# A change to a kernel

A Trainium2 kernel in raw Bass. Each change is traced through the code before it is run; then its result is given, and at the end why.

## The inputs

From the reference program:

~~~python
kernel_name = 'mk_adaln_ffn_d2_seqx_r8_36c87a'
~~~

The reference program's inputs, by name, type and shape:

~~~text
x: float32 [128, 32, 256]
itok_B_0_7: int32 [128]
L0_cond_weights: float32 [8, 32, 32]
L0_ffn_Wg: float32 [256, 4]
L0_ffn_bg: float32 [4]
L0_ffn_W1: float32 [4, 256, 1024]
L0_ffn_W2: float32 [4, 1024, 256]
L1_cond_Wg: float32 [256, 1024]
L1_cond_Wu: float32 [256, 1024]
L1_cond_Wd: float32 [1024, 256]
L1_cond_Ag: float32 [8, 256, 16]
L1_cond_Bg: float32 [8, 16, 1024]
L1_cond_Au: float32 [8, 256, 16]
L1_cond_Bu: float32 [8, 16, 1024]
L1_cond_Ad: float32 [8, 1024, 16]
L1_cond_Bd: float32 [8, 16, 256]
L1_ffn_weight: float32 [256, 256]
L1_ffn_scale_weight: float32 [256]
L1_ffn_bias: float32 [256]
~~~

## The kernel

This version passes the check below. Parts that the changes do not touch are left out, as marked.

~~~python
import concourse.bass as bass
from concourse import mybir
from contextlib import ExitStack
import numpy as np
P = 128
TOK, D, HID = 4096, 256, 1024
G = TOK // P
E, CAP = 4, 1024
Q = CAP // P
KD, KH = D // P, HID // P
BT = 512
GB = BT // P
NB0, NB1 = E * CAP // BT, TOK // BT
NAD = 8
C = 6
SB = BT // 32
# ... lines 17 to 43 left out
def adaln_moe_lora(nc, A, outT):
# ... lines 45 to 48 left out
    x1_rows = nc.dram_tensor("x1_rows", (TOK + P, D), f32).ap()
    b_rows = nc.dram_tensor("b_rows", (2 * P, ROWB), f32).ap()
    ctx = ExitStack()
    with ctx:
# ... lines 53 to 60 left out
        def sem(name):
            return ctx.enter_context(nc.semaphore(name))
        def packed(name, widths, dt):
            t, at, views = sb(name, [P, sum(widths.values())], dt), 0, {}
# ... lines 65 to 71 left out
        ident, iota, before, restart = vf["ident"], vf2["iota"], vf2["before"], vf2["restart"]
# ... lines 73 to 78 left out
        ident_r = sb("ident_r", [P, P], f32r)
        warm = sb("warm", [P, 1], f32)
        adapter_mask, sample_at = before, vi["sample"]
# ... lines 82 to 115 left out
        w1, w2 = two("w1", [P, KD, HID]), two("w2", [P, KH, D])
        w1_raw, w2_raw = sb("w1_raw", [P, KD, HID], f32), sb("w2_raw", [P, KH, D], f32)
# ... lines 118 to 127 left out
        xs = [two(f"xs{i}", [P, KD, BT]) for i in range(2)]
        hid = [two(f"hid{i}", [P, BT]) for i in range(4)]
        hf = [sb(f"hf{i}", [P, BT], f32) for i in range(2)]
# ... lines 131 to 154 left out
        goes_is, sample_id = sb("goes_is", [P, P], bf16), sb("sample_id", [P, P], bf16)
# ... lines 156 to 183 left out
        x1_sb = [sb(f"x1_sb{i}", [P, GB, D], f32) for i in range(2)]
# ... lines 185 to 195 left out
        bank = [ctx.enter_context(nc.psum_tensor(f"bank{i}", [P, BT], f32)) for i in range(8)]
        def y_at(b, q):
            if b == NB0 - 1:
                return bank[4 + q][:, 0:D]
            return bank[2 + 2 * (b % 2) + q // 2][:, (q % 2) * D:(q % 2 + 1) * D]
        pack_in, pack2_in = sem("pack_in"), sem("pack2_in")
        xT_in = [sem(f"xT_in{i}") for i in range(8)]
        x_in = [sem(f"x_in{i}") for i in range(8)]
        fold_w_in, raw0_in, raw1_in = sem("fold_w_in"), sem("raw0_in"), sem("raw1_in")
        flat_out = [sem(f"flat_out{i}") for i in range(4)]
        x1_init, spare_out = sem("x1_init"), sem("spare_out")
        zeroed = sem("zeroed")
        z_mm, z_ev, z_tr, z_in = sem("z_mm"), sem("z_ev"), sem("z_tr"), sem("z_in")
        mix_rows, mixed = sem("mix_rows"), sem("mixed")
        logit_mm, logit_ev, logit_tr = sem("logit_mm"), sem("logit_ev"), sem("logit_tr")
        fold_in, item_mm, item_ev = sem("fold_in"), sem("item_mm"), sem("item_ev")
        ident_in = sem("ident_in")
        hi0, lo0 = sem("hi0"), sem("lo0")
        hi1, lo1 = sem("hi1"), sem("lo1")
        hi1_late, lo1_late = sem("hi1_late"), sem("lo1_late")
        chain = sem("chain")
        asked, counted = sem("asked"), sem("counted")
        ranks_in, ranked = sem("ranks_in"), sem("ranked")
        prob_in, vals_own, vals_in = sem("prob_in"), sem("vals_own"), sem("vals_in")
        route_in, route_mm, route_out = sem("route_in"), sem("route_mm"), sem("route_out")
        gathered, scattered = [sem(f"gathered{i}") for i in range(GB)], sem("scattered")
        up0, gelu0, hi_0, hid0, down0 = sem("up0"), sem("gelu0"), sem("hi_0"), sem("hid0"), sem("down0")
        xsT, xs_hi, xs_lo = sem("xsT"), sem("xs_hi"), sem("xs_lo")
# ... lines 224 to 229 stand in the diff
                                                         sem("phi1"), sem("hid1"), sem("down1"))
        v_mm, v_ev, v_hi, v_lo = sem("v_mm"), sem("v_ev"), sem("v_hi"), sem("v_lo")
        acc1, out_ev = sem("acc1"), sem("out_ev")
        out_done = [sem(f"out_done{i}") for i in range(2)]
        b_out, packed_in, placed, ids_mm, ids_in = (sem("b_out"), sem("packed_in"), sem("placed"), sem("ids_mm"),
                                                    sem("ids_in"))
        b_in = [sem(f"b_in{i}") for i in range(2)]
        a_in = sem("a_in")
        SPLITS = [(raw[n], w) for n, w in (("wg", wg), ("wu", wu), ("ag", ag), ("au", au), ("wd", wd), ("bd", bd))]
        NPLAIN = 4
        LATE_SPLITS = [(raw[n], w) for n, w in (("bg", bg), ("bu", bu), ("ad", ad))]
        def pieces(t):
            n = max(1, 1024 // t.shape[2])
            return [slice(a, min(a + n, t.shape[1])) for a in range(0, t.shape[1], n)]
        NP1 = sum(len(pieces(r)) for r, _ in SPLITS)
# ... lines 245 to 252 stand in the diff
            mine = range(side * SB // 2, (side + 1) * SB // 2)
            to = [queue.value_load(sample_at[0:1, t * SB + i:t * SB + i + 1], min_val=0, max_val=TOK // 32 - 1) for i in mine]
            for k in range(KD):
                queue.wait_ge(out_ev, KD * t + k + 1)
                for i, s_ in zip(mine, to):
                    queue.dma_start(out_v[:, k, bass.ds(s_, 1), :], out_sb[1][:, k, i * 32:(i + 1) * 32].unsqueeze(1)
                                    ).then_inc(out_done[1], 16)
        block = ctx.enter_context(nc.Block())
        @block.sync
        def _(sp):
            xT_v = A["xT"].rearrange("(k p) n -> p k n", p=P)
            x_v = A["x"].rearrange("(g p) d -> p g d", p=P)
            sp.dma_start(pack_i[:, :], A["pack_i"]).then_inc(pack_in, 16)
            sp.dma_start(pack_f[:, :], A["pack_f"]).then_inc(pack_in, 16)
            for i in range(8):
                sp.dma_start(xT[i][:, :, :], xT_v[:, :, i * BT:(i + 1) * BT]).then_inc(xT_in[i], 16)
                if i == 0:
                    sp.dma_start(pack_f2[:, :], A["pack_f2"]).then_inc(pack2_in, 16)
            sp.wait_ge(xT_in[5], 16)
            for i in range(8):
                sp.dma_start(x_sb[:, i * GB:(i + 1) * GB, :], x_v[:, i * GB:(i + 1) * GB, :]).then_inc(x_in[i], 16)
            sp.wait_ge(x_in[5], 16)
            for dst, src in ((wfT, A["wfT"]), (wdT, A["wdT"]), (bdT, A["bdT"])):
                sp.dma_start(dst[:, :, :], src.rearrange("(k p) n -> p k n", p=P)).then_inc(fold_w_in, 16)
            def load_expert(e, done):
                sp.dma_start(w1_raw[:, :, :], A["L0_ffn_W1"][e].rearrange("(k p) n -> p k n", p=P)).then_inc(done, 16)
                sp.dma_start(w2_raw[:, :, :], A["L0_ffn_W2"][e].rearrange("(k p) n -> p k n", p=P)).then_inc(done, 16)
            sp.wait_ge(x_in[7], 16)
            load_expert(0, raw0_in)
            sp.wait_ge(zeroed, 2)
            for rows in (x1_rows, flat_rows):
                sp.dma_start(rows[TOK:TOK + P, :], zeros[:, :]).then_inc(spare_out, 16)
            sp.wait_ge(x_in[7], 16)
            for n, src in (("wg", A["L1_cond_Wg"]), ("wu", A["L1_cond_Wu"]), ("ag", A["ag_all"]), ("au", A["au_all"])):
                sp.dma_start(raw[n][:, :, :], src.rearrange("(k p) n -> p k n", p=P)).then_inc(raw1_in, 16)
            flat_v = flat_rows[0:TOK].rearrange("(g p) d -> p g d", p=P)
            for i in range(8):
                sp.wait_ge(item_ev, (i + 1) * GB)
                sp.dma_start(flat_v[:, i * GB:(i + 1) * GB, :], flat_st[i % 4][:, :, :]).then_inc(flat_out[i % 4], 16)
            for n, src in (("bg", A["bg_all"]), ("bu", A["bu_all"]), ("ad", A["ad_all"])):
                sp.dma_start(raw[n][:, :, :], src.rearrange("(k p) n -> p k n", p=P)).then_inc(raw1_in, 16)
            for e in range(1, E):
                if e == 1:
                    sp.wait_ge(lo0, 4)
                else:
                    sp.wait_ge(w1_new, KH * (e - 1))
                    sp.wait_ge(w2_new, KH * (e - 1))
                load_expert(e, raw0_in)
                if e == 1:
                    sp.wait_ge(gathered[GB - 1], 32)
                    for i in range(4):
                        r = slice(i * TOK // 4, (i + 1) * TOK // 4)
                        sp.dma_start(x1_rows[r, :], A["x"][r, :]).then_inc(x1_init, 16)
                    sp.wait_ge(lo1, NP1)
                    sp.wait_ge(lo1_late, 3)
# ... lines 308 to 313 stand in the diff
                    s_ = sp.value_load(sample_at[0:1, t * SB + i:t * SB + i + 1], min_val=0, max_val=TOK // 32 - 1)
                    sp.dma_start(out_v[:, :, bass.ds(s_, 1), :], out_sb[t % 2][:, :, i * 32:(i + 1) * 32].unsqueeze(2)
                                 ).then_inc(out_done[t % 2], 16)
            last_stores(sp, 0)
            sp.wait_ge(out_done[0], 16 * SB * NB1 // 2)
            sp.wait_ge(out_done[1], 16 * SB * (NB1 // 2 - 1 + KD))
        @block.gpsimd
        def _(pool):
# ... lines 322 to 328 left out
            for r, (hi, lo) in ((w1_raw, w1), (w2_raw, w2)):
                for a in pieces(r):
                    n += 1
                    pool.wait_ge(hi0, n)
                    pool.tensor_tensor(lo[:, a, :], r[:, a, :], hi[:, a, :].bitcast(f32), ALU.subtract).then_inc(lo0, 1)
# ... lines 334 to 339 left out
            pool.tensor_tensor(prob_rest[:, :, :], prob[:, :, :], vals[:, :, :, 3], ALU.subtract).then_inc(vals_own, 1)
# ... lines 341 to 343 left out
            pool.tensor_tensor(vals[:, :, :, 5], prob_rest[:, :, :], vals[:, :, :, 4], ALU.subtract).then_inc(vals_in, 1)
            n = 0
            for r, (hi, lo) in SPLITS:
                for a in pieces(r):
                    n += 1
                    pool.wait_ge(hi1, n)
                    pool.tensor_tensor(lo[:, a, :], r[:, a, :], hi[:, a, :].bitcast(f32), ALU.subtract).then_inc(lo1, 1)
# ... lines 351 to 360 left out
            def scatter(b):
                e, half = b // 2, b % 2
                if b:
                    pool.wait_ge(scattered, 16 * GB * b)
                for q in range(GB):
                    pool.wait_ge(y_out, GB * b + q + 1)
                    pool.indirect_dma_start(
                        out=x1_rows[:, :],
                        out_offset=bass.IndirectOffsetOnAxis(ap=slot_row[:, e, half * GB + q:half * GB + q + 1], axis=0),
                        in_=y_sb[half][:, q, :], in_offset=None, compute_op=ALU.add).then_inc(scattered, 16)
# ... lines 371 to 381 left out
                    scatter(b - 1)
            def gather_b(t):
                if t >= 2:
                    pool.wait_ge(acc1, t - 1)
                pool.indirect_dma_start(
                    out=b_pair[t % 2][:, :].bitcast(f32), out_offset=None, in_=b_rows[:, :],
                    in_offset=bass.IndirectOffsetOnAxis(ap=b_row[:, t:t + 1], axis=0)).then_inc(b_in[t % 2], 16)
# ... lines 389 to 399 stand in the diff
                gather_b(t)
            scatter(NB0 - 1)
            pool.wait_ge(scattered, 16 * GB * NB0)
            pool.wait_ge(ids_in, 5)
            for t in range(2):
                gather_x1(t)
            for t in range(2, NB1):
# ... lines 407 to 409 left out
        def _(act):
            act.wait_ge(pack_in, 32)
            act.activation(ident_r[:, :], ident, ACT.Copy).then_inc(ident_in, 1)
            for h in range(2):
# ... lines 414 to 416 left out
                act.activation(zT[:, :], bank[2 + 5 * h][:, :], ACT.Copy).then_inc(z_ev, 1)
                if h == 0:
                    act.wait_ge(mix_rows, 1)
                    act.wait_ge(zeroed, 2)
                    for s in range(2):
                        r = slice(32 * s, 32 * s + 32)
                        act.activation(mix[r, :, r], mix_row[r, :, :], ACT.Copy).then_inc(mixed, 1)
            for h in range(2):
                act.wait_ge(logit_mm, h + 1)
                act.activation(logitT[:, h, :], bank[5 + h][:, :], ACT.Copy).then_inc(logit_ev, 1)
            for n in range(ITEMS):
                act.wait_ge(item_mm, n + 1)
                src = bank[n % 4]
                if n < G:
                    if n >= 4 * GB and n % GB == 0:
                        act.wait_ge(flat_out[n // GB % 4], 16 * (n // GB // 4))
# ... lines 433 to 439 left out
                if n == ROWS_BEFORE_SPLITS:
                    act.wait_ge(raw0_in, 32)
                    for r, (hi, lo) in ((w1_raw, w1), (w2_raw, w2)):
                        for a in pieces(r):
                            act.activation(hi[:, a, :], r[:, a, :], ACT.Copy).then_inc(hi0, 1)
                if n == G - 1:
# ... lines 446 to 449 left out
                    for r, (hi, lo) in SPLITS[:NPLAIN]:
                        for a in pieces(r):
                            act.activation(hi[:, a, :], r[:, a, :], ACT.Copy).then_inc(hi1, 1)
            act.wait_ge(item_ev, ITEMS)
            for r, (hi, lo) in SPLITS[NPLAIN:]:
                for a in pieces(r):
                    act.activation(hi[:, a, :], r[:, a, :], ACT.Copy).then_inc(hi1, 1)
            act.wait_ge(raw1_in, 112)
            for r, (hi, lo) in LATE_SPLITS:
                act.activation(hi[:, :, :], r[:, :, :], ACT.Copy).then_inc(hi1_late, 1)
            act.activation(warm[:, :], cols[:, 0:1], ACT.Gelu)
# ... lines 461 to 501 stand in the diff
                    at_ = act.value_load(pair_at[0:1, bass.ds(2 * t + i, 1)], min_val=0, max_val=P - RANK)
                    r = slice(i * RANK, (i + 1) * RANK)
                    act.activation(a_pair[par][:, :, 0:3, r],
                                   a_all[0][:, :, bass.ds(at_, RANK)].bitcast(f32).unsqueeze(2).to_broadcast(
                                       [P, 2 * KD + KH, 3, RANK]), ACT.Copy)
                    last = act.activation(a_pair[par][:, :, 3, r], a_all[1][:, :, bass.ds(at_, RANK)].bitcast(f32), ACT.Copy)
                last.then_inc(a_in, 1)
# ... lines 509 to 515 stand in the diff
                act.activation(x1T[par][:, k, :], bank[7][:, :], ACT.Copy)
                act.activation(x1s[par][0][:, k, :], bank[7][:, :], ACT.Copy).then_inc(x1_act, 1)
            def steps1(t, par, first, last):
                for h in range(KH):
                    s = KH * t + h
                    act.wait_ge(gate1, s + 1)
                    if not (first and h < 2):
                        act.wait_ge(prod1, s - 1)
# ... lines 524 to 530 left out
            for k in range(KD):
                act.wait_ge(x1_t, k + 1)
                act.activation(x1s[0][0][:, k, :], bank[4 + k][:, :], ACT.Copy).then_inc(x1_act, 1)
# ... lines 534 to 545 left out
        def _(dve):
# ... lines 547 to 655 left out
            def route_make(e, part, parts=4):
                g = slice(part * G // parts, (part + 1) * G // parts)
                n = G // parts
                link(dve.tensor_tensor(onehot_q[:, g, :], over(pos_q[:, e, g], Q),
                                       iota_b[:, 0:Q].unsqueeze(1).to_broadcast([P, n, Q]), ALU.is_equal))
                dve.tensor_tensor(slotted[:, g, :, :], over(onehot_q[:, g, :], C),
                                  vals[:, e, g, :].unsqueeze(2).to_broadcast([P, n, Q, C]), ALU.mult)
                dve.tensor_tensor(onehot_r[:, g, :], over(pos_r[:, e, g], P),
                                  iota_b[:, :].unsqueeze(1).to_broadcast([P, n, P]), ALU.is_equal).then_inc(route_in, 1)
            def route_read(e):
                dve.wait_ge(route_mm, e + 1)
                link(dve.tensor_copy(routed[:, :, :], bank[7][:, 0:Q * C].rearrange("p (q c) -> p q c", c=C)))
                link(dve.scalar_tensor_tensor(route_t[:, 0, :], routed[:, :, 1], float(P), routed[:, :, 0], ALU.mult, ALU.add))
                link(dve.tensor_scalar(route_t[:, 1, :], routed[:, :, 2], -1.0, 1.0, ALU.mult, ALU.add))
                link(dve.scalar_tensor_tensor(slot_row[:, e, :], route_t[:, 1, :], cols[:, 1:2], route_t[:, 0, :], ALU.mult, ALU.add))
                link(dve.tensor_tensor(route_t[:, 2, :], routed[:, :, 3], routed[:, :, 4], ALU.add))
                dve.tensor_tensor(slot_p[:, e, :], route_t[:, 2, :], routed[:, :, 5], ALU.add).then_inc(route_out, 1)
# ... lines 673 to 675 left out
            def slots_lo(b, k, src):
                dve.wait_ge(xs_hi, KD * b + k + 1)
                hi, lo = xs[b % 2]
                dve.tensor_tensor(lo[:, k, :], src[:, :], hi[:, k, :].bitcast(f32), ALU.subtract).then_inc(xs_lo, 1)
            n_new = 0
            def new_lo(lo, hi, r, done):
                nonlocal n_new
                n_new += 1
                dve.wait_ge(nw_hi, n_new)
                dve.tensor_tensor(lo, r, hi.bitcast(f32), ALU.subtract).then_inc(done, 1)
            def count_adapters():
                link(dve.tensor_copy(sample_f[:, :], vi["sample"]))
                link(dve.tensor_tensor(adapters[:, :, :], sample_f[:, :].unsqueeze(1).to_broadcast([P, NAD, P]),
                                       over(vf2_iota8, P), ALU.is_equal))
                link(dve.tensor_reduce(left[:, 0, :], adapters[:, :, :], AX.X, ALU.add))
                link(dve.tensor_scalar(left[:, 0, :], left[:, 0, :], float(NAD), None, ALU.mult))
            def rank_samples():
                link(dve.tensor_tensor(adapters[:, 0, :], sample_f[:, :], ident, ALU.mult))
                link(dve.tensor_reduce(own_id[:, :], adapters[:, 0, :], AX.X, ALU.add))
                dve.tensor_scalar(adapter_is[:, :], vf2_iota8, own_id[:, :], None, ALU.is_equal)
                link(dve.scalar_tensor_tensor(adapters[:, 0, :], sample_f[:, :], own_id[:, :], before, ALU.is_equal, ALU.mult))
                link(dve.tensor_reduce(sample_rank[:, :], adapters[:, 0, :], AX.X, ALU.add))
                dve.tensor_copy(order[:, 0, :], vf2_iota8)
                dve.tensor_scalar(order[:, 1, :], vf2_iota8, -1.0, None, ALU.mult)
                link(dve.tensor_scalar(sample_rank[:, :], sample_rank[:, :], float(NAD), None, ALU.mult))
            def choose_pair(t):
                link(dve.tensor_tensor(keys[:, 0, :], order[:, 0, :], left[:, t, :], ALU.add))
                link(dve.tensor_tensor(keys[:, 1, :], order[:, 1, :], left[:, t, :], ALU.subtract))
                link(dve.tensor_reduce(ends[:, :], keys[:, :, :], AX.X, ALU.max))
                link(dve.tensor_tensor(pair_is[:, t, :, :], keys[:, :, :], over(ends[:, :], NAD), ALU.is_equal))
                link(dve.scalar_tensor_tensor(order[:, :, :], pair_is[:, t, 1, :].unsqueeze(1).to_broadcast([P, 2, NAD]),
                                              -DEAD, order[:, :, :], ALU.mult, ALU.add))
            def fill_tile(t):
                link(dve.tensor_tensor(taken[:, :], pair_is[:, t, 1, :], left[:, t, :], ALU.mult))
                link(dve.tensor_reduce(small8[:, :], taken[:, :], AX.X, ALU.add))
                link(dve.tensor_scalar(fill8[:, t:t + 1], small8[:, :], -1.0, float(NAD * SB), ALU.mult, ALU.add))
                link(dve.tensor_tensor(rest[:, :], left[:, t, :], taken[:, :], ALU.subtract))
                link(dve.tensor_scalar(taken[:, :], pair_is[:, t, 0, :], fill8[:, t:t + 1], None, ALU.mult))
                link(dve.tensor_tensor(left[:, t + 1, :], rest[:, :], taken[:, :], ALU.subtract))
            def sample_places():
                own_t = lambda n: adapter_is[:, :].unsqueeze(1).to_broadcast([P, n, NAD])
                link(dve.tensor_tensor(place[:, :, :], left[:, :, :], own_t(NB1 + 1), ALU.mult))
                link(dve.tensor_reduce(left_at[:, :], place[:, :, :], AX.X, ALU.add))
                link(dve.tensor_tensor(place[:, 0:NB1, :], pair_is[:, :, 1, :], own_t(NB1), ALU.mult))
                link(dve.tensor_reduce(off_at[:, :], place[:, 0:NB1, :], AX.X, ALU.add))
                link(dve.tensor_tensor(off_at[:, :], off_at[:, :], fill8[:, :], ALU.mult))
                link(dve.scalar_tensor_tensor(off_at[:, :], iota[:, 0:NB1], float(NAD * SB), off_at[:, :], ALU.mult, ALU.add))
                link(dve.tensor_tensor(off_at[:, :], off_at[:, :], left_at[:, 1:NB1 + 1], ALU.subtract))
            def sample_goes():
                link(dve.tensor_scalar(below[:, :], left_at[:, :], sample_rank[:, :], None, ALU.is_gt))
                link(dve.tensor_tensor(below[:, 0:NB1], below[:, 0:NB1], below[:, 1:NB1 + 1], ALU.subtract))
                link(dve.tensor_tensor(off_at[:, :], off_at[:, :], below[:, 0:NB1], ALU.mult))
                link(dve.tensor_reduce(goes_to[:, :], off_at[:, :], AX.X, ALU.add))
                link(dve.tensor_scalar(goes_to[:, :], goes_to[:, :], sample_rank[:, :], 1.0 / NAD, ALU.add, ALU.mult))
                link(dve.tensor_copy(sample_id[:, :], cols[:, 0:1].to_broadcast([P, P])))
                dve.tensor_scalar(goes_is[:, :], iota, goes_to[:, :], None, ALU.is_equal).then_inc(placed, 1)
            def pair_rows():
                link(dve.tensor_tensor(pair_prod[:, :, :], pair_is[:, :, :, :].rearrange("p t i a -> p (t i) a"),
                                       vf2_iota8.unsqueeze(1).to_broadcast([P, NB1 * 2, NAD]), ALU.mult))
                link(dve.tensor_reduce(pair_id[:, :, :].rearrange("p t i -> p (t i)"), pair_prod[:, :, :], AX.X, ALU.add))
                link(dve.tensor_scalar(pair_at[:, :], pair_id[:, :, :].rearrange("p t i -> p (t i)"), float(RANK), None, ALU.mult))
                link(dve.tensor_tensor(b_row_f[:, 0, :], pair_id[:, :, 1], pair_id[:, :, 0], ALU.subtract))
                link(dve.scalar_tensor_tensor(b_row_f[:, 1, :], b_row_f[:, 0, :], cols[:, 3:4], pair_id[:, :, 0], ALU.mult, ALU.add))
                link(dve.tensor_scalar(b_row[:, :], b_row_f[:, 1, :], float(RANK), cols[:, 5:6], ALU.mult, ALU.add))
                mask_t = adapter_mask[:, :].rearrange("p (t i) -> p t i", t=NB1)
                link(dve.scalar_tensor_tensor(mask_t, iota[:, 0:SB].unsqueeze(1).to_broadcast([P, NB1, SB]), float(NAD),
                                              over(fill8[:, :], SB), ALU.mult, ALU.is_lt))
                dve.tensor_scalar(adapter_mask[:, :], adapter_mask[:, :], cols[:, 4:5], cols[:, 3:4], ALU.mult, ALU.add
                                  ).then_inc(packed_in, 1)
            def sample_rows():
                dve.wait_ge(ids_mm, 1)
                dve.tensor_copy(sample_at[:, :], bank[2][:, 0:P]).then_inc(ids_in, 1)
                for b4 in range(4):
                    r = slice(32 * b4, 32 * b4 + 32)
                    dve.tensor_scalar(x1_row[r, :], bank[2][r, 0:P].rearrange("p (j b) -> p j b", b=4)[:, :, b4], 32.0,
# ... lines 751 to 799 stand in the diff
                                         src[:, :].rearrange("p (s n) -> p s n", n=32), over(m, 32), ALU.mult)
            def x1_low(par, n, k, src):
                dve.wait_ge(x1_act, n)
                dve.tensor_tensor(x1s[par][1][:, k, :], src, x1s[par][0][:, k, :].bitcast(f32),
                                  ALU.subtract).then_inc(x1_lo, 1)
            def u_parts(t, j, parts, src):
                n = 2 * t + j + 1
                dve.wait_ge(u_mm, n)
                masked(um[j], src, t).then_inc(u_ev, 1)
                dve.wait_ge(u_ev, n)
# ... lines 810 to 821 left out
            def finish_out(t, par, wait_store, halves=False):
                if wait_store is not None:
# ... lines 824 to 829 left out
            def steps1(t, par, pair, first, last):
                for h in range(KH):
                    s = KH * t + h
                    if h == 2 and not first:
                        before_ = pair if par else pair - 1
                        prior = None if isinstance(pair, int) and before_ <= 0 else 16 * SB * before_
# ... lines 836 to 846 left out
                    dve.tensor_tensor(hid1[h % 4][1][:, :], prod[h % 2][:, :], hid1[h % 4][0][:, :].bitcast(f32),
                                      ALU.subtract).then_inc(hid1_s, 1)
# ... lines 849 to 870 left out
        def _(pe):
            def product(out, lhs, rhs, start, stop):
                (lh, ll), (rh, rl) = lhs, rhs
                pe.matmul(out, lh, rh, start=start, stop=False, skip_group_check=True)
                pe.matmul(out, lh, rl, start=False, stop=False, skip_group_check=True)
                return pe.matmul(out, ll, rh, start=False, stop=stop, skip_group_check=True)
            def at(parts, *index):
                return tuple(p[index] for p in parts)
            every = slice(None)
# ... lines 880 to 918 left out
            def item(n):
# ... lines 920 to 924 left out
                if n < G:
                    if n % GB == 0:
                        pe.wait_ge(x_in[n // GB], 16)
# ... lines 928 to 959 left out
            def route(e):
                if e:
                    pe.wait_ge(route_out, e)
                for g in range(G):
                    if g % (G // 4) == 0:
                        pe.wait_ge(route_in, 4 * e + g // (G // 4) + 1)
                    last = pe.matmul(bank[7][:, 0:Q * C], onehot_r[:, g, :], slotted[:, g, :, :].rearrange("p q c -> p (q c)"),
                                     start=g == 0, stop=g == G - 1)
                last.then_inc(route_mm, 1)
            def slots_transposed(b, k, into):
                if b:
                    pe.wait_ge(xs_lo, KD * b + k)
                for c in range(GB):
                    if b == 0 and k == 0 and c:
                        keep_busy(WAIT_ROWS, bank[2], w1)
                    pe.wait_ge(gathered[c], 16 * (b + 1))
                    last = pe.transpose(into[:, c * P:(c + 1) * P].bitcast(f32r), xg[:, c, k * P:(k + 1) * P].bitcast(f32r), ident_r[:, :])
                last.then_inc(xsT, 1)
            route(0)
            pe.wait_ge(ident_in, 1)
            pe.wait_ge(lo0, 4)
            pe.wait_ge(item_ev, ITEMS)
            keep_busy(WAIT_GATHER, bank[2], w1)
# ... lines 983 to 1039 stand in the diff
            def with_pair(out, par, i, rhs, start, stop):
                hi, lo = rhs
                pe.matmul(out[:, :], a_pair[par][:, i, :, :].rearrange("p a r -> p (a r)"), hi, start=start, stop=False,
                          skip_group_check=True)
                return pe.matmul(out[0:96, :], a_pair[par][:, i, 0:3, :].rearrange("p a r -> p (a r)"), lo, start=False, stop=stop,
                                 skip_group_check=True)
            def low_rank(par, i, into):
                for k in range(KD):
                    last = with_pair(into, par, i * KD + k, at(x1s[par], every, k, every), k == 0, k == KD - 1)
# ... lines 1049 to 1057 stand in the diff
                    low_rank(par, 0, bank[7])
                if h == 6:
                    pe.wait_ge(u_ev, 2 * t + 1)
                    low_rank(par, 1, bank[7])
            def base_half(w, par, out, h):
                hc = slice(h * P, (h + 1) * P)
                for k in range(KD):
                    product(out[:, :], at(w, every, k, hc), at(x1s[par], every, k, every), start=k == 0, stop=False)
            def pair_half(par, pair, i, u, out, h, done, u_parts_done):
                if h == 0:
                    pe.wait_ge(u_lo, u_parts_done)
                    pe.wait_ge(b_in[par], 16 * (pair + 1))
# ... lines 1070 to 1089 left out
            def steps1(t, par, pair, first, last):
                for h in range(KH):
# ... lines 1092 to 1100 left out
                    if not (first and h < 2):
                        base_half(wu, par, bank[2 + h % 2], h)
                    pair_half(par, pair, 1, uu[par], bank[2 + h % 2], h, up1, 2 * t + 2)
                    if h >= 2:
                        down1_(s - 2, h - 2, t, par, first)
                    elif not first:
                        down1_(s - 2, KH - 2 + h, t - 1, 1 - par, False)
                    if not last:
                        prepare(t + 1, 1 - par, pair + par, h)
# ... lines 1110 to 1117 stand in the diff
                for i, (w_hi, w_lo) in enumerate((wg, wu)):
                    pe.matmul(bank[2 * i][:, :], w_hi[:, k, hc], x1s[0][0][:, k, :], start=k == 0, stop=False, skip_group_check=True)
                    pe.matmul(bank[2 * i][:, :], w_lo[:, k, hc], x1s[0][0][:, k, :], start=False, stop=False, skip_group_check=True)
            pe.wait_ge(x1_lo, KD)
            pe.wait_ge(a_in, 1)
            low_rank(0, 0, bank[7])
            low_rank(0, 1, bank[6])
            for i, (w_hi, _) in enumerate((wg, wu)):
                for k in range(KD):
                    pe.matmul(bank[2 * i][:, :], w_hi[:, k, hc], x1s[0][1][:, k, :], start=False, stop=False, skip_group_check=True)
# ... lines 1128 to 1182 left out
~~~

## The check

Each version is built for the chip and then run in the instruction-level simulator with its race detector on. The run must end, and the outputs must be finite and agree with the reference within bounds. A version can fail by a data race, a semaphore race, a deadlock, NaN or inf, wrong values, a read of memory that it has not written, or a refusal by the build. The simulator fills memory that was never written with NaN and refuses most reads of bytes that still belong to an earlier tile.

## Change 1, to the kernel above

~~~diff
--- before.py
+++ after.py
@@ -224,6 +224,7 @@
         y_out = sem("y_out")
         nw_hi, w1_new, w2_new = sem("nw_hi"), sem("w1_new"), sem("w2_new")
         x1_in = [sem(f"x1_in{i}") for i in range(2)]
+        first_in = [sem(f"first_in{q}") for q in range(GB)]
         x1_t, x1_act, x1_lo = sem("x1_t"), sem("x1_act"), sem("x1_lo")
         u_mm, u_ev, u_hi, u_lo = sem("u_mm"), sem("u_ev"), sem("u_hi"), sem("u_lo")
         gate1, up1, silu1, prod1, phi1, hid1_s, down1 = (sem("gate1"), sem("up1"), sem("silu1"), sem("prod1"),
@@ -245,8 +246,14 @@
         ITEMS = G + KH // 2 + 1
         ROWS_BEFORE_SPLITS = 22
         ROWS_FIRST = 12
+        LAST0 = KH * (NB0 - 1)
+        STEPS0 = LAST0 + 2 * KH
+        def step0(s):
+            part = max(0, (s - LAST0) // KH)
+            n = BT // 2 if s >= LAST0 else BT
+            return min(s // KH, NB0 - 1), s % KH, part, slice(part * n, (part + 1) * n), slice(0, n)
         PLAN_STEPS = [*range(4 * KH + 2, 5 * KH + 2), *range(6 * KH, 7 * KH)]
-        WAIT_GATHER, WAIT_ROWS, WAIT_PARTS0, WAIT_X1 = 8, 2, 6, 32
+        WAIT_GATHER, WAIT_ROWS, WAIT_PARTS0, WAIT_X1 = 8, 2, 6, 40
         out_v = outT.rearrange("k p (s n) -> p k s n", n=32)
         def last_stores(queue, side):
             t = NB1 - 1
@@ -308,6 +315,12 @@
                     for i, part in enumerate(b_all):
                         sp.dma_start(b_rows[i * P:(i + 1) * P, :], part[:, 0, :].bitcast(f32)).then_inc(b_out, 16)
             sp.wait_ge(ids_in, 1)
+            x1_v = x1_rows[0:TOK].rearrange("(s n) d -> n s d", n=32)
+            first = [sp.value_load(sample_at[0:1, i:i + 1], min_val=0, max_val=TOK // 32 - 1) for i in range(SB // 2)]
+            sp.wait_ge(scattered, 16 * GB * NB0)
+            for i, s_ in enumerate(first):
+                r = slice(i % GB * 32, i % GB * 32 + 32)
+                sp.dma_start(x1_sb[0][r, i // GB, :].unsqueeze(1), x1_v[:, bass.ds(s_, 1), :]).then_inc(first_in[i // GB], 16)
             for t in range(NB1 - 1):
                 sp.wait_ge(out_ev, KD * (t + 1))
                 for i in range(SB):
@@ -389,11 +402,11 @@
             def gather_x1(t):
                 if t >= 2:
                     pool.wait_ge(x1_t, KD * (t - 1))
-                for q in range(GB):
+                for q in range(GB // 2 if t == 0 else 0, GB):
                     pool.indirect_dma_start(
                         out=x1_sb[t % 2][:, q, :], out_offset=None, in_=x1_rows[:, :],
                         in_offset=bass.IndirectOffsetOnAxis(ap=x1_row[:, t * GB + q:t * GB + q + 1], axis=0),
-                    ).then_inc(x1_in[t % 2], 16)
+                    ).then_inc(first_in[q] if t == 0 else x1_in[t % 2], 16)
             pool.wait_ge(b_out, 32)
             pool.wait_ge(packed_in, 1)
             for t in range(2):
@@ -461,41 +474,42 @@
             def slots_hi(b, k, src):
                 act.wait_ge(xsT, KD * b + k + 1)
                 act.activation(xs[b % 2][0][:, k, :], src[:, :], ACT.Copy).then_inc(xs_hi, 1)
-            def rows_of_y(b):
+            def rows_of_y(b, quarters):
                 e = b // 2
-                if b >= 2:
+                if b >= 2 and quarters[0] == 0:
                     act.wait_ge(scattered, 16 * GB * (b - 1))
-                for q in range(GB):
-                    if b == NB0 - 1:
-                        act.wait_ge(down0, KH * NB0 - GB + q + 1)
+                for q in quarters:
+                    if b == NB0 - 1 and q >= 2:
+                        act.wait_ge(down0, STEPS0 - GB + q + 2)
                     elif q == 0:
                         act.wait_ge(down0, KH * (b + 1))
                     act.activation(y_sb[b % 2][:, q, :], y_at(b, q), ACT.Copy,
                                    scale=slot_p[:, e, (b % 2) * GB + q:(b % 2) * GB + q + 1]).then_inc(y_out, 1)
             for k in range(KD):
                 slots_hi(0, k, bank[6 + k])
-            for b in range(NB0):
-                for h in range(KH):
-                    s = KH * b + h
-                    act.wait_ge(up0, s + 1)
-                    if s >= 2:
-                        act.wait_ge(hid0, s - 1)
-                    act.activation(hf[s % 2][:, :], bank[s % 2][:, :], ACT.Gelu).then_inc(gelu0, 1)
-                    if h == 1 and b:
-                        rows_of_y(b - 1)
-                    if h in (4, 6) and b + 1 < NB0:
-                        slots_hi(b + 1, (4, 6).index(h), bank[6])
-                    if b % 2 and b < NB0 - 1:
-                        if h == 0:
-                            act.wait_ge(raw0_in, 32 * (b // 2 + 2))
-                        hc = slice(h * P, (h + 1) * P)
-                        act.activation(w1[0][:, :, hc], w1_raw[:, :, hc], ACT.Copy).then_inc(nw_hi, 1)
-                        if h >= 2:
-                            act.wait_ge(down0, s - 1)
-                            act.activation(w2[0][:, h - 2, :], w2_raw[:, h - 2, :], ACT.Copy).then_inc(nw_hi, 1)
-                    if b and b % 2 == 0 and h < 2:
+            for s in range(STEPS0):
+                b, h, part, _, n = step0(s)
+                act.wait_ge(up0, s + 1)
+                if s >= 2:
+                    act.wait_ge(hid0, s - 1)
+                act.activation(hf[s % 2][:, n], bank[s % 2][:, n], ACT.Gelu).then_inc(gelu0, 1)
+                if h == 1 and part:
+                    rows_of_y(b, (0, 1))
+                elif h == 1 and b:
+                    rows_of_y(b - 1, range(GB))
+                if h in (4, 6) and b + 1 < NB0:
+                    slots_hi(b + 1, (4, 6).index(h), bank[6])
+                if b % 2 and b < NB0 - 1:
+                    if h == 0:
+                        act.wait_ge(raw0_in, 32 * (b // 2 + 2))
+                    hc = slice(h * P, (h + 1) * P)
+                    act.activation(w1[0][:, :, hc], w1_raw[:, :, hc], ACT.Copy).then_inc(nw_hi, 1)
+                    if h >= 2:
                         act.wait_ge(down0, s - 1)
-                        act.activation(w2[0][:, KH - 2 + h, :], w2_raw[:, KH - 2 + h, :], ACT.Copy).then_inc(nw_hi, 1)
+                        act.activation(w2[0][:, h - 2, :], w2_raw[:, h - 2, :], ACT.Copy).then_inc(nw_hi, 1)
+                if b and b % 2 == 0 and h < 2:
+                    act.wait_ge(down0, s - 1)
+                    act.activation(w2[0][:, KH - 2 + h, :], w2_raw[:, KH - 2 + h, :], ACT.Copy).then_inc(nw_hi, 1)
             def adapter_columns(t, par, done):
                 act.wait_ge(*done)
                 for i in range(2):
@@ -509,7 +523,7 @@
             act.wait_ge(lo1, NP1)
             act.wait_ge(lo1_late, 3)
             adapter_columns(0, 0, (packed_in, 1))
-            rows_of_y(NB0 - 1)
+            rows_of_y(NB0 - 1, (2, 3))
             act.activation(warm[:, :], cols[:, 0:1], ACT.Silu)
             def x1_parts(par, n, k):
                 act.wait_ge(x1_t, n)
@@ -751,49 +765,48 @@
                                       cols[r, 2:3], ALU.mult, ALU.add).then_inc(ids_in, 1)
             for k in range(KD):
                 slots_lo(0, k, bank[6 + k])
-            for b in range(NB0):
-                for h in range(KH):
-                    s = KH * b + h
-                    hi, lo = hid[s % 4]
-                    dve.wait_ge(gelu0, s + 1)
-                    if s >= 4:
-                        dve.wait_ge(down0, s - 3)
-                    dve.tensor_copy(hi[:, :], hf[s % 2][:, :]).then_inc(hi_0, 1)
-                    dve.wait_ge(hi_0, s + 1)
-                    dve.tensor_tensor(lo[:, :], hf[s % 2][:, :], hi[:, :].bitcast(f32), ALU.subtract).then_inc(hid0, 1)
-                    if h in (4, 6) and b + 1 < NB0:
-                        slots_lo(b + 1, (4, 6).index(h), bank[6])
-                    if b < E - 1 and 1 <= h < 5:
-                        if h == 1 and b:
-                            dve.wait_ge(route_mm, b + 1)
-                        route_make(b + 1, h - 1)
-                    if b < E - 1 and h == 7:
-                        route_read(b + 1)
-                    if b == 0 and h in (0, 5, 6):
-                        j = (0, 5, 6).index(h)
-                        dve.wait_ge(hi1_late, j + 1)
-                        r, (hi_, lo_) = LATE_SPLITS[j]
-                        dve.tensor_tensor(lo_[:, :, :], r[:, :, :], hi_[:, :, :].bitcast(f32), ALU.subtract).then_inc(lo1_late, 1)
-                    if b % 2 and b < NB0 - 1:
-                        hc = slice(h * P, (h + 1) * P)
-                        new_lo(w1[1][:, :, hc], w1[0][:, :, hc], w1_raw[:, :, hc], w1_new)
-                        if h >= 2:
-                            new_lo(w2[1][:, h - 2, :], w2[0][:, h - 2, :], w2_raw[:, h - 2, :], w2_new)
-                    if b and b % 2 == 0 and h < 2:
-                        new_lo(w2[1][:, KH - 2 + h, :], w2[0][:, KH - 2 + h, :], w2_raw[:, KH - 2 + h, :], w2_new)
-                    if b == 4 and h < 2:
-                        count_adapters() if h == 0 else rank_samples()
-                    if s in PLAN_STEPS:
-                        n = PLAN_STEPS.index(s)
-                        choose_pair(n // 2) if n % 2 == 0 else fill_tile(n // 2)
-                    if b == NB0 - 1 and h == 0:
-                        pair_rows()
-                    if b == NB0 - 1 and h == 1:
-                        sample_places()
-                    if b == NB0 - 1 and h == 2:
-                        sample_goes()
-                    if b == NB0 - 1 and h == 5:
-                        sample_rows()
+            for s in range(STEPS0):
+                b, h, part, _, n = step0(s)
+                hi, lo = hid[s % 4]
+                dve.wait_ge(gelu0, s + 1)
+                if s >= 4:
+                    dve.wait_ge(down0, s - 3)
+                dve.tensor_copy(hi[:, n], hf[s % 2][:, n]).then_inc(hi_0, 1)
+                dve.wait_ge(hi_0, s + 1)
+                dve.tensor_tensor(lo[:, n], hf[s % 2][:, n], hi[:, n].bitcast(f32), ALU.subtract).then_inc(hid0, 1)
+                if h in (4, 6) and b + 1 < NB0:
+                    slots_lo(b + 1, (4, 6).index(h), bank[6])
+                if b < E - 1 and 1 <= h < 5:
+                    if h == 1 and b:
+                        dve.wait_ge(route_mm, b + 1)
+                    route_make(b + 1, h - 1)
+                if b < E - 1 and h == 7:
+                    route_read(b + 1)
+                if b == 0 and h in (0, 5, 6):
+                    j = (0, 5, 6).index(h)
+                    dve.wait_ge(hi1_late, j + 1)
+                    r, (hi_, lo_) = LATE_SPLITS[j]
+                    dve.tensor_tensor(lo_[:, :, :], r[:, :, :], hi_[:, :, :].bitcast(f32), ALU.subtract).then_inc(lo1_late, 1)
+                if b % 2 and b < NB0 - 1:
+                    hc = slice(h * P, (h + 1) * P)
+                    new_lo(w1[1][:, :, hc], w1[0][:, :, hc], w1_raw[:, :, hc], w1_new)
+                    if h >= 2:
+                        new_lo(w2[1][:, h - 2, :], w2[0][:, h - 2, :], w2_raw[:, h - 2, :], w2_new)
+                if b and b % 2 == 0 and h < 2:
+                    new_lo(w2[1][:, KH - 2 + h, :], w2[0][:, KH - 2 + h, :], w2_raw[:, KH - 2 + h, :], w2_new)
+                if b == 4 and h < 2:
+                    count_adapters() if h == 0 else rank_samples()
+                if s in PLAN_STEPS:
+                    i = PLAN_STEPS.index(s)
+                    choose_pair(i // 2) if i % 2 == 0 else fill_tile(i // 2)
+                if s == LAST0:
+                    pair_rows()
+                if s == LAST0 + 2:
+                    sample_places()
+                if s == LAST0 + 4:
+                    sample_goes()
+                if s == LAST0 + KH:
+                    sample_rows()
             def masked(dst, src, t):
                 m = adapter_mask[:, bass.ds(t * SB, SB)]
                 return dve.tensor_tensor(dst[:, :].rearrange("p (s n) -> p s n", n=32),
@@ -983,57 +996,48 @@
             for k in range(KD):
                 slots_transposed(0, k, bank[6 + k])
             keep_busy(WAIT_PARTS0, bank[2], w1)
-            def down(s):
-                b, h = s // KH, s % KH
+            def down(s, split=False):
+                b, h, part, _, n = step0(s)
                 pe.wait_ge(hid0, s + 1)
-                if h == 0 and b >= 2:
+                if h == 0 and b >= 2 and not part:
                     pe.wait_ge(y_out, GB * (b - 1))
                 if b % 2 == 0 and b:
                     pe.wait_ge(w2_new, KH * (b // 2 - 1) + h + 1)
-                for q in range(GB):
-                    out = y_at(b, q)
-                    last = product(out, at(hid[s % 4], every, slice(q * P, (q + 1) * P)), at(w2, every, h, every),
+                for i in range(n.stop // P):
+                    q = 2 * part + i
+                    last = product(y_at(b, q), at(hid[s % 4], every, slice(i * P, (i + 1) * P)), at(w2, every, h, every),
                                    start=h == 0 and (q % 2 == 0 or b == NB0 - 1), stop=h == KH - 1)
-                last.then_inc(down0, 1)
-            for b in range(NB0):
-                for h in range(KH):
-                    s = KH * b + h
-                    if s >= 2:
-                        pe.wait_ge(gelu0, s - 1)
-                    if h == 0:
-                        pe.wait_ge(xs_lo, KD * (b + 1))
-                    if b % 2 == 0 and b:
-                        pe.wait_ge(w1_new, KH * (b // 2 - 1) + h + 1)
-                    for k in range(KD):
-                        last = product(bank[s % 2][:, :], at(w1, every, k, slice(h * P, (h + 1) * P)),
-                                       at(xs[b % 2], every, k, every), start=k == 0, stop=k == KD - 1)
-                    last.then_inc(up0, 1)
-                    if 2 <= s < KH * NB0 - 2:
-                        down(s - 2)
-                    if h in (3, 5) and b + 1 < NB0:
-                        slots_transposed(b + 1, (3, 5).index(h), bank[6])
-                    if h == 6 and b < E - 1:
-                        route(b + 1)
-                    if h == 4 and b == NB0 - 1:
-                        pe.wait_ge(placed, 1)
-                        pe.wait_ge(y_out, GB * (NB0 - 1))
-                        pe.matmul(bank[2][:, 0:P], sample_id[:, :], goes_is[:, :], start=True, stop=True).then_inc(ids_mm, 1)
-            def down_quarter(s, q):
-                pe.wait_ge(hid0, s + 1)
-                return product(y_at(NB0 - 1, q), at(hid[s % 4], every, slice(q * P, (q + 1) * P)), at(w2, every, s % KH, every),
-                               start=False, stop=s == KH * NB0 - 1)
-            end = KH * NB0
-            for q in range(2):
-                for s in range(end - 4, end - 1):
-                    down_quarter(s, q)
-            for q in range(GB):
-                for s in range(end - 4 if q >= 2 else end - 1, end):
-                    last = down_quarter(s, q)
-                last.then_inc(down0, 1)
+                    if split:
+                        last.then_inc(down0, 1)
+                if not split:
+                    last.then_inc(down0, 1)
+            for s in range(STEPS0):
+                b, h, part, c, n = step0(s)
+                if s >= 2:
+                    pe.wait_ge(gelu0, s - 1)
+                if h == 0 and not part:
+                    pe.wait_ge(xs_lo, KD * (b + 1))
+                if b % 2 == 0 and b:
+                    pe.wait_ge(w1_new, KH * (b // 2 - 1) + h + 1)
+                for k in range(KD):
+                    last = product(bank[s % 2][:, n], at(w1, every, k, slice(h * P, (h + 1) * P)),
+                                   at(xs[b % 2], every, k, c), start=k == 0, stop=k == KD - 1)
+                last.then_inc(up0, 1)
+                if s >= 2:
+                    down(s - 2)
+                if h in (3, 5) and b + 1 < NB0:
+                    slots_transposed(b + 1, (3, 5).index(h), bank[6])
+                if h == 6 and b < E - 1:
+                    route(b + 1)
+                if s == LAST0 + KH - 1:
+                    pe.wait_ge(placed, 1)
+                    pe.wait_ge(y_out, GB * (NB0 - 1))
+                    pe.matmul(bank[2][:, 0:P], sample_id[:, :], goes_is[:, :], start=True, stop=True).then_inc(ids_mm, 1)
+            down(STEPS0 - 2)
+            down(STEPS0 - 1, split=True)
             def x1_transposed(par, loads, prior, k, into):
                 pe.wait_ge(x1_in[par], loads)
-                if prior is not None:
-                    pe.wait_ge(*prior)
+                pe.wait_ge(*prior)
                 for c in range(GB):
                     last = pe.transpose(into[:, c * P:(c + 1) * P].bitcast(f32r), x1_sb[par][:, c, k * P:(k + 1) * P].bitcast(f32r), ident_r[:, :])
                 last.then_inc(x1_t, 1)
@@ -1049,9 +1053,9 @@
                 last.then_inc(u_mm, 1)
             def prepare(t, par, pair, h):
                 if h == 3:
-                    x1_transposed(par, 16 * GB * (pair + 1), (u_ev, 2 * t), 0, bank[7])
+                    x1_transposed(par, 16 * GB * (pair + par), (u_ev, 2 * t), 0, bank[7])
                 if h == 4:
-                    x1_transposed(par, 16 * GB * (pair + 1), (x1_act, KD * t + 1), 1, bank[7])
+                    x1_transposed(par, 16 * GB * (pair + par), (x1_act, KD * t + 1), 1, bank[7])
                 if h == 5:
                     pe.wait_ge(x1_lo, KD * (t + 1))
                     pe.wait_ge(a_in, t + 1)
@@ -1110,8 +1114,13 @@
             pe.wait_ge(lo1, NP1)
             pe.wait_ge(lo1_late, 3)
             keep_busy(WAIT_X1, bank[0], wg)
-            for k in range(KD):
-                x1_transposed(0, 16 * GB, None, k, bank[4 + k])
+            for c in range(GB):
+                pe.wait_ge(first_in[c], 16 * GB if c < GB // 2 else 16)
+                for k in range(KD):
+                    last = pe.transpose(bank[4 + k][:, c * P:(c + 1) * P].bitcast(f32r),
+                                        x1_sb[0][:, c, k * P:(k + 1) * P].bitcast(f32r), ident_r[:, :])
+                    if c == GB - 1:
+                        last.then_inc(x1_t, 1)
             hc = slice(0, P)
             for k in range(KD):
                 pe.wait_ge(x1_act, k + 1)
~~~

### Trace

1. The diff, hunk by hunk.
 - Semaphores: four new ones, `first_in[0..3]`.
 - Constants: `LAST0`=56, `STEPS0`=72, helper `step0`; `WAIT_X1` 32 to 40.
 - SP: eight `value_load`s of `sample_at`, a wait on `scattered`, eight DMAs into `x1_sb[0]` quarters 0 and 1.
 - Pool: `gather_x1(0)` covers only q=2,3 and increments `first_in[q]`.
 - ACT: `rows_of_y` takes quarters; the loop is flat over 72 steps; the call after the loop does (2,3).
 - DVE: flat loop; planning work moved to s=56, 58, 60, 64.
 - PE: `down` with parts and `split`; `down_quarter` removed; the ids matmul moves to s=63; `x1_transposed` always waits on `prior`; `prepare` waits on `pair + par`; first x1 transposes go by quarter.

2. `step0` by hand.
 - s=0: b=0, part 0, c=0:512, n=0:512. s=55: (55-56)//8=-1, so part 0, b=6, h=7.
 - s=56: b=7, h=0, part 0, c=0:256, n=0:256. s=63: h=7.
 - s=64: part 1, b=min(8,7)=7, h=0, c=256:512, n=0:256. s=71: h=7.
 - Steps 56..71 run all eight h over tokens 0..255 and then over 256..511.
 - In `down`, `n.stop // P` is 4 or 2, and q=2*part+i gives 0,1 then 2,3. Hid columns `i*P` stay in 0..255, the half that DVE wrote. The data mapping is right.

3. Do the bank 0/1, `hf` and `hid` rings hold?
 - PE at s waits `gelu0` >= s-1, so the Gelu of s-2 has left bank[s%2]. ACT waits `hid0` >= s-1 before reusing `hf[s%2]`. DVE waits `down0` >= s-3, meaning down(s-4) is complete.
 - `down0` gets one increment per step through down(70), reaching 71; the split down(71) adds two, for 73. At s=71 the wait is 68, made by down(67).
 - Gelu reads only `bank[s % 2][:, n]`, columns that step's `start` matmul wrote. Closed.

4. Accumulation in y banks at the last block: `y_at(7,q)` is `bank[4+q][:, 0:D]`, one group per bank.
 - `start=h == 0 and (... or b == NB0 - 1)` opens banks 4,5 at down(56) and banks 6,7 at down(64). No start clears another open group.
 - Banks 4,5 held block 5. down(56) has part 0 and waits `y_out` >= 24, blocks 0..5 evacuated.
 - down(64) skips that wait. Bank 6 last held the slot transpose for block 7; PE waited `xs_lo` >= 16 at s=56, and `slots_lo` follows `slots_hi` through `xs_hi`. Bank 7 last held route(3), read by DVE at s=23; down(64) waits `hid0` >= 65, from a much later DVE instruction. DVE is a strict FIFO, and `route_read(3)` also passed linked steps. Closed.

5. Does ACT read y early, or in the wrong bank?
 - s=57: part 0, so `rows_of_y(6, range(GB))` waits `down0` >= 56, downs 0..55. PE issues down(55) at s=57 after raising `up0` to 58, which ACT needs.
 - s=65: `rows_of_y(7,(0,1))`; q=0 takes the `elif` and waits 64, downs 0..63, both quarters finished. PE's down(63) needs `hid0` 64, which needs `gelu0` 64 and `down0` 60. No cycle.
 - PE then writes banks 6,7 while ACT reads 4,5, so no bank is shared.
 - Final call: q=2 waits 72-4+2+2=72, q=3 waits 73. The first split increment makes 72 with q=2 done; the second makes 73. Exact.
 - `y_sb[1]` reuse: (0,1) waits `scattered` >= 384, blocks 0..5. The (2,3) call skips it, but the same engine already met it. Scatter(5) needs no `y_out` above 24 and otherwise only earlier work, so no loop of waits.

6. Planning steps. `PLAN_STEPS` is 34..41 and 48..55, sixteen steps for eight choose/fill pairs.
 - `pair_rows` at 56, `sample_places` at 58 and `sample_goes` at 60 keep their order.
 - PE at s=63 waits `placed` (DVE s=60) and `y_out` >= 28 (ACT s=57), then writes bank 2. Block 6's y in bank 2 is thus read out.
 - DVE at s=64 waits `ids_mm`; PE issued that matmul before s=64's `up0`. No deadlock.
 - Is bank 2 rewritten while `sample_rows` reads it? Its next printed writer is the layer-1 up projection, after `first_in[2]` and `first_in[3]`. Pool issues those gathers only after `ids_in` >= 5, all reads. Closed.

7. Loop variables: DVE's `n` is now a slice, and the PLAN index was renamed `i`. `route_make` and `u_parts` have their own `n`, as does `x1_parts` by parameter. PE's `c` is rebound by the later `for c`. No clobber.

8. New SP loads. Destination `x1_sb[0][r, i // GB, :].unsqueeze(1)` is [32,1,256]; source `x1_v[:, bass.ds(s_, 1), :]` is [32,1,256], row s*32+n, with s at most 127 and so inside TOK.
 - Same rows as the gather? `x1_row` takes column j*4+b4 for partition block b4, times 32, plus `cols[r, 2:3]`, whose fill is unprinted but must be the row in the sample. For i=6: q=1, block 2, sample column 6=4*1+2. It matches.
 - Partitions come from dim 0 alone, a contiguous 32-row slice, so the Trainium skill's SBUF rule is met. dtype is f32 both sides, so no cast on HWDGE.
 - Eight registers are held at once; `last_stores` also holds eight in `to`.

9. Is the DRAM read ordered after the accumulating scatters? SP waits `scattered` >= 16*4*8=512, the total of all increments, so partial completions cannot meet it. Each scatter block waits for its predecessors. `sample_at` is read after `ids_in` >= 1, whose first increment is its copy. Nothing printed writes `x1_rows` afterwards.
 - Can SP stall others there? Its `b_rows` stores and expert loads precede it; `out_ev` work comes after PE has these loads. `scattered` needs ACT, PE, DVE and Pool, none waiting for a later SP item. No cycle.

10. `first_in` counts. i=0..3 add 64 to `first_in[0]`, i=4..7 add 64 to `first_in[1]`; Pool adds 16 each to [2] and [3]. PE waits 64, 64, 16, 16. The skill's DMA page warns that only the full increment proves landing; each wait is the full total, with one issuing engine per semaphore.
 - The first PE writes to banks 4,5 follow `first_in[0]`, hence `scattered` 512, hence `y_out` 32: ACT has read all of banks 4..7. That also covers the later `low_rank` into 7 and 6.
 - `keep_busy(WAIT_X1, bank[0], wg)` follows down(71), which waited `hid0` 72, so Gelu no longer reads bank 0.
 - Interleaved k=0/k=1 transposes use separate banks and disjoint columns; at c=3 `x1_t` becomes 1 after bank 4 and 2 after bank 5. MATMULs complete in program order. ACT reading bank 4 overlaps only bank 5 work.

11. The shifted `x1_in` waits. par 0 now receives only t=2,4,6: 64, 128, 192. `prepare(2,0,1)` waits 64, `prepare(4,0,2)` 128, `prepare(6,0,3)` 192. par 1 receives t=1,3,5,7: `prepare(1,1,0)` waits 64 and `prepare(7,1,3)` 256. All exact.
 - Can a later gather fill an earlier wait? Gather t=4 waits `x1_t` >= 6, past tile 2's transposes. Gather t=2 waits `x1_t` >= 2, so `x1_sb[0]` from tile 0 is consumed, SP's half included.
 - Removing the `None` case is safe: `prepare` always passes a tuple, and the tile 0 call is replaced.

12. Weighing. No printed access is unordered and every count is exact. Unprinted lines might wait on `x1_in[0]` or `down0`, but none is shown. The riskiest new access is SP's read of `x1_rows` into `x1_sb[0]`, closed by `sp.wait_ge(scattered, 16 * GB * NB0)` and by PE's `first_in` waits of 64. The forecast is that the version passes.

Verdict before the run: it passes the check (chance of passing: 88 in 100).

### Result

The version passed the check. It also gave the right result on a Trainium2 chip.

## Why change 1 passed

A near version failed with a data race:

~~~text
PsumBankConflict: PSUM bank conflict (core 0): Activation READ(bank6) and the earlier PE WRITE(bank6) both use PSUM bank 6, partitions 0-31, and nothing orders them: the earlier instruction is PE instruction #1541 and engine Activation is only synchronized with PE instructions through #1538.
Prior Instruction I-7437 :  PE Matmult out=[dt.float32@bank6_set:[[512, 128], [1, 256]]] in=[dt.float32r@w2_hi_94_set+1792:[[2048, 128], [1, 256]], dt.float32r@hid3_lo_118_set:[[512, 128], [1, 128]]] start_tensor_calc=False stop_tensor_calc=True tile_size=(128, 128) tile_position=(0, 0)  update:S[down0]++1
[cut]
~~~

From that version to this one:

~~~diff
--- before.py
+++ after.py
@@ -481,5 +481,5 @@
                 for q in quarters:
                     if b == NB0 - 1 and q >= 2:
-                        act.wait_ge(down0, STEPS0 - GB + q + 1)
+                        act.wait_ge(down0, STEPS0 - GB + q + 2)
                     elif q == 0:
                         act.wait_ge(down0, KH * (b + 1))
~~~

The weakest place is the handover of bank 6 from PE to ACT. `down(STEPS0 - 1, split=True)` raises `down0` once per quarter. Downs 0 to 70 give 71, q=2 in bank 6 makes 72, and q=3 in bank 7 makes 73. The passing line `act.wait_ge(down0, STEPS0 - GB + q + 2)` gives exactly 72 and 73.

The near version used `+ 1`, giving 71 and 72, each one increment early. ACT could then read bank 6 after down(70), while the last product of q=2 was still to come. The message fits. The earlier write reads `hid3_lo` (71 % 4 = 3), columns 0 to 127, with stop set, and itself raises `down0`. It is PE instruction #1541, while ACT is synchronized only through #1538. Instructions #1539 to #1541 are the three matmuls of that one `product`.

The deciding rule is that ACT may read a bank that PE wrote only once it is ordered after PE's last write there, here by a wait that this write's own increment, or that of a later PE matmul, satisfies. The race detector enforces it. The Trainium skill's PSUM page says that two engines in one bank and quadrant at once raise an error and can return wrong data.

Quarters 0 and 1 are covered by a wait of 64, made by downs 0 to 63. The new SP loads follow `sp.wait_ge(scattered, 16 * GB * NB0)`, which is 512, all scatters. PE waits 64, 64, 16 and 16 on `first_in`.

The trace in hindsight. The forecast was right. Step 5 decided it: it computed 72 and 73 and matched them to the two split increments, the very count the near version missed. Steps 9 to 11 closed the SP loads and the shifted `x1_in` counts.

Step 1 is false in "planning work moved to s=56, 58, 60, 64": `pair_rows` stood at s=56 before as well. Only the other three calls moved, from 57, 58 and 61.

Step 4 leaned on the unprinted `link`, and step 8 on the unprinted fill of `cols[r, 2:3]` and on a guess about registers. The pass supports the row mapping and settles that eight held values build. Step 12's doubt about unseen waits on `x1_in[0]` or `down0` is settled by the pass too, and the right result on the chip agrees.

To carry over. When a change makes the last step of an accumulation raise its semaphore once per part, recount each reader's wait: it must be at least all earlier increments plus those up to and including its own part's final matmul.
